# A change to a kernel

A Trainium2 kernel in raw Bass. Each change is traced through the code before it is run; then its result is given, and at the end why.

## The inputs

The reference program's inputs, by name, type and shape:

~~~text
x: float32 [64, 32, 512]
itok_Bx16_0_63: int32 [64, 16]
itok_B_207_1644: int32 [64]
itok_B_0_7: int32 [64]
itok_B_2182_4065: int32 [64]
_lenS: int32 [64]
L0_cond_Wq: float32 [4096, 512]
L0_cond_Wk: float32 [1024, 512]
L0_cond_Wv: float32 [1024, 512]
L0_cond_Wo: float32 [512, 4096]
L0_cond_q_norm_w: float32 [128]
L0_cond_k_norm_w: float32 [128]
L0_cond_k_cache: float32 [64, 32, 8, 128]
L0_cond_v_cache: float32 [64, 32, 8, 128]
L1_cond_W_sess: float32 [8, 32, 64]
L1_cond_b_sess: float32 [8, 64]
L1_cond_W2: float32 [64, 32]
L1_cond_b2: float32 [32]
~~~

## The kernel

This version passes the check below. Parts that the changes do not touch are left out, as marked.

~~~python
import math
from contextlib import ExitStack
import numpy as np
import concourse.bass as bass
from concourse import mybir
F32, F32R = mybir.dt.float32, mybir.dt.float32r
I32, U32 = mybir.dt.int32, mybir.dt.uint32
ALU = mybir.AluOpType
ACT = mybir.ActivationFunctionType
B, S, HID = 64, 32, 512
D, HQ, HK = 128, 32, 8
PAGES, PSIZE, NPP = 64, 32, 16
L = NPP * PSIZE
KEYS = L + S
P = 128
BT = P // S
NT = B // BT
NP = HK // 2
REP = HQ // HK
QH = 2 * REP
CH = HID // P
BLK = L // P
QC, KC, VC = QH * D, 2 * D, 2 * D
WC = QC + KC + VC
ROW = KC + VC
UN = 2 * BT
PU = UN * NT
SCALE = 1.0 / float(np.sqrt(D))
EPS = 1e-6
BIG = float(2.0 ** 101)
HALF = D // 2
N_SESS, MAX_C, HID1, N_SRC = 8, 32, 64, 32
TURN_PARTS = []
# ... lines 34 to 39 left out
ROUND = 1.5 * 2.0 ** 23
PI_DOWN = 3.1415925
C_ID, C_RAMP, C_FREQ, C_IOTA = 0, P, P + L, P + L + HALF
C_TOK = P + 2 * L + HALF
C_PAIR = C_TOK + 1
C_ALL = C_PAIR + NP
def cond_resid_kernel(nc, x, xT, wqkv, wo, norm_w, kv, table, lens, lens_b, sess_c, sess_b, chan, seq,
                      w_sess, b_sess, w2, b2, cst, out):
    ctx = ExitStack()
    with ctx:
        def sb(name, shape, dt=F32):
            return ctx.enter_context(nc.sbuf_tensor(name, shape, dt))
        def sem(name):
            return ctx.enter_context(nc.semaphore(name))
        WH, WL = sb("WH", [P, CH, WC], F32R), sb("WL", [P, CH, WC], F32R)
        WOH, WOL = sb("WOH", [P, QH, HID], F32R), sb("WOL", [P, QH, HID], F32R)
        XR = sb("XR", [P, CH, P])
        XH, XL = sb("XH", [P, CH, P], F32R), sb("XL", [P, CH, P], F32R)
        KV = sb("KV", [P, BT, BLK, ROW])
        KT = sb("KT", [P, 2, 2, KEYS], F32R)
        PB = sb("PB", [P, 2, KEYS])
        PTS = sb("PTS", [P, 2, BLK, P])
        PN = sb("PN", [P, UN, P])
        OTH, OTL = sb("OTH", [P, 2, QH, P], F32R), sb("OTL", [P, 2, QH, P], F32R)
        QTH = [sb(f"QTH{i}", [P, 2, BT, REP, S], F32R) for i in range(2)]
        QTL = [sb(f"QTL{i}", [P, 2, BT, REP, S], F32R) for i in range(2)]
        KN = sb("KN", [P, 2, 2, 2, P], F32R)
        VN = sb("VN", [P, 2, VC])
        STAGE = sb("STAGE", [P, 2, HID])
        QU = sb("QU", [P, 2 * (QC + KC) + REP * D])
        AREAS = [QU[:, i * 1024:(i + 1) * 1024].rearrange("p (c n) -> p c n", c=2) for i in range(3)] + [STAGE[:, :, :]]
        QN, U, V = QU[:, 0:QC + KC], QU[:, QC + KC:2 * (QC + KC)], QU[:, 2 * (QC + KC):]
        MASK = sb("MASK", [P, 2, KEYS])
        ACC = sb("ACC", [P, HID])
        TAB = sb("TAB", [P, 4, D])
        IDENT = sb("IDENT", [P, P])
        RAMP = sb("RAMP", [P, L])
        IDX = sb("IDX", [P, NT * BT * BLK], I32)
        IDXC = sb("IDXC", [P, 2, BT * BLK], U32)
        LENB = sb("LENB", [P, B])
        PAIR = sb("PAIR", [P, NP])
        BIAS, RSUM, RS = sb("BIAS", [P, UN]), sb("RSUM", [P, UN]), sb("RS", [P, UN])
        SS, RV, RSTD = (sb(n, [P, QH + 2]) for n in ("SS", "RV", "RSTD"))
        EXPO = sb("EXPO", [P, REP])
        ANG = PB[:, :, :].rearrange("p i k -> p (i k)")[:, 0:NT * HALF]
        TURNS = PN[:, :, :].rearrange("p u k -> p (u k)")
        SIN = MASK[:, :, :].rearrange("p i k -> p (i k)")[:, 0:NT * HALF]
        TABS = KV[:, :, :, :].rearrange("p b k (c d) -> p (b k) c d", d=D)
        NW = PTS[:, 0, 0:2, :]
        LENP = PTS[:, 1, 0, 0:NT]
        LENI = PTS[:, 1, 1, 0:NT].bitcast(I32)
        LENBI = PTS[:, 1, 2, 0:B].bitcast(I32)
        FREQ = PTS[:, 1, 3, 0:HALF]
        TOK = PTS[:, 1, 3, HALF:HALF + 1]
        KF = KV[:, :, :, :].rearrange("p b k c -> p (b k c)")
        X1 = KF[:, 0:1024].rearrange("p (i n) -> p i n", i=2)
        XM = KF[:, 1024:2048].rearrange("p (i n) -> p i n", i=2)
        HB = KF[:, 2048:4096].rearrange("p (i h n) -> p i h n", i=2, h=2)
        Y = KF[:, 4096:5120].rearrange("p (i n) -> p i n", i=2)
        Z = KF[:, 5120:6144].rearrange("p (i n) -> p i n", i=2)
        WS = QU[:, 0:1024].rearrange("p (t n) -> p t n", t=NT)
        WB = QU[:, 1024:1536].rearrange("p (i h n) -> p i h n", i=2, h=2)
        W2B = QU[:, 1536:1792].rearrange("p (h n) -> p h n", h=2)
        IOTA, BSR = QU[:, 1792:2304], QU[0:B, 2304:2304 + HID1]
        CM, SEQ, BS = QU[:, 2400:2416], QU[:, 2416:2432], QU[:, 2432:2464]
        CHANI, SEQI, SESSC = (QU[:, a:a + NT].bitcast(I32) for a in (2464, 2480, 2496))
        IDXW, SESS = QU[:, 2512:2528].bitcast(U32), QU[0:B, 2528:2529].bitcast(I32)
        ROWS, B2C = QU[:, 2530:2532], QU[:, 2532:2533]
        L1_SESS, L1_PAR = 2 + BT, 1 + 4 * BT
        D_CST = BT + 5
        def bank(name, shape):
            return ctx.enter_context(nc.psum_tensor(name, shape, F32))
        pS = bank("pS", [P, 1024])
        pKT, pPT, pO, pPN = (bank(n, [P, 512]) for n in ("pKT", "pPT", "pO", "pPN"))
        pF = [bank(f"pF{i}", [P, 512]) for i in range(2)]
        SPLIT = KEYS // 2
        pSC = pS[:, :].rearrange("p (i n) -> p i n", i=2)[:, :, 0:SPLIT]
        accd = nc.dram_tensor("accd", (NP + 1, NT, P, HID), F32, kind="Internal").ap()
        tabd = nc.dram_tensor("tabd", (NT, P, 4 * D), F32, kind="Internal").ap()
        d_cst, d_small, d_x0, d_tab, d_xr, d_acc, d_out, d_wo = (
            sem("d_" + n) for n in ("cst", "small", "x0", "tab", "xr", "acc", "out", "wo"))
        d_w = [sem(f"d_w{i}") for i in range(4)]
        d_kv = [sem(f"d_kv{i}") for i in range(BT)]
        d_tabs = [sem(f"d_tabs{i}") for i in range(BT)]
        t_s, t_kt, t_pt, t_pv, t_qkv, t_op, t_qt = (sem("t_" + n) for n in ("s", "kt", "pt", "pv", "qkv", "op", "qt"))
        a_kth, a_pt, a_exp, a_norm, a_oth, a_qkv, a_qth, a_xh, a_wh, a_woh, a_sin = (
            sem("a_" + n) for n in ("kth", "pt", "exp", "norm", "oth", "qkv", "qth", "xh", "wh", "woh", "sin"))
        v_ktl, v_pn, v_max, v_otl, v_rs, v_ss, v_var, v_qn, v_v = (
            sem("v_" + n) for n in ("ktl", "pn", "max", "otl", "rs", "ss", "var", "qn", "v"))
        v_qtl, v_xl, v_wl, v_wol, v_op, v_mask, v_idx, v_angle, v_tabs, v_own = (
            sem("v_" + n) for n in ("qtl", "xl", "wl", "wol", "op", "mask", "idx", "angle", "tabs", "own"))
        g_rstd, g_u, g_rope, g_new = (sem("g_" + n) for n in ("rstd", "u", "rope", "new"))
        v_step, g_step, s_step = (sem(n) for n in ("v_step", "g_step", "s_step"))
        CRED = UN
        e_par, e_sess, e_w, e_b = (sem("e_" + n) for n in ("par", "sess", "w", "b"))
        e_x = [sem(f"e_x{i}") for i in range(2)]
        e_out = [sem(f"e_out{i}") for i in range(2)]
        f_zero, f_idx, f_bt, f_bs, f_xm, f_h, f_gelu, f_y, f_yb, f_m, f_z = (
            sem("f_" + n) for n in ("zero", "idx", "bt", "bs", "xm", "h", "gelu", "y", "yb", "m", "z"))
        block = ctx.enter_context(nc.Block())
        def pairs(e, tile, after):
            def pair(p, T0, nxt):
                tile(p, T0, 0, 0, True, 2, nxt)
                tile(p, T0 + 1, 1, 1, False, 2, nxt)
                with e.Fori(0, (NT - 4) // 2) as i:
                    tile(p, T0 + i * 2 + 2, i * 2 + 2, 0, False, 2, nxt)
                    tile(p, T0 + i * 2 + 3, i * 2 + 3, 1, False, 2, nxt)
                tile(p, T0 + NT - 2, NT - 2, 0, False, 1, nxt)
                tile(p, T0 + NT - 1, NT - 1, 1, False, 0, nxt)
                after(p, T0 + NT, nxt)
            with e.Fori(0, NP - 1) as p:
                pair(p, p * NT, True)
            pair(NP - 1, (NP - 1) * NT, False)
        def done(T, u):
            return T * UN + (u + 1)
        def third(j):
            h0, n = ((QH, 2), (0, REP), (REP, REP))[j]
            return h0, n, slice(h0 * D, (h0 + n) * D)
        PROJ = [[(0, 0, 8)], [(0, 8, 12), (1, 0, 4)], [(1, 4, 12)], [(2, 0, 8)], [(2, 8, 12)], [], [], []]
        PROJ_LAST = [[], [], [(0, 0, 8)], [(0, 8, 12), (1, 0, 4)], [(1, 4, 12)], [(2, 0, 6)], [(2, 6, 12)], []]
        OUTP = [None] * 4 + [(0, 4), (4, 12), (12, 18), (18, 24)]
        OUTP_LAST = [None] * 5 + [(0, 6), (6, 12), (12, 24)]
        PIECES = 6
        AREA = (3, 0, 1, 2, 3, 0)
        PIECE_NO = (0, 0, 0, 0, 1, 1)
        PIECES_OF = [[0], [1], [2, 3], [4], [5], [], [], []]
        HEADS_FIRST = [[0], [1], [], [2], [3], [], [4], []]
        HEADS_SECOND = [[5], [], [6], [7], [], [], [], []]
        def slots_of(j, ahead):
            return (1, 2, 4)[j] if ahead else (3, 4, 6)[j]
        def piece(w, k):
            j, half = divmod(k, 2)
            cols = slice(QC, WC) if j == 0 else third(j)[2]
            return w[:, 2 * half:2 * half + 2, cols]
        def pieces(p, k):
            return p * PIECES + (k + 1)
        def area_count(p, k):
            if AREA[k] in (0, 3):
                return p * 2 + (PIECE_NO[k] + 1)
            return p + 1
        def by_head(ap, n):
            return ap.rearrange("p (h d) -> p h d", h=n)
        def o_turned(dst, u, par):
            b, hk = divmod(u, 2)
            return dst[:, par, hk * REP:(hk + 1) * REP, b * S:(b + 1) * S]
        def q_turned(q, part, j, par):
            if j == 0:
                return KN[:, par, part, :, :]
            return q[par][:, j - 1, :, :, :].rearrange("p b h s -> p h b s")
        def f_turned(j):
            if j == 0:
                return pF[0][:, 0:2 * P].rearrange("p (h n) -> p h n", h=2)
            return pF[0][:, :].rearrange("p (h b s) -> p h b s", h=REP, b=BT)
        @block.sync
        def _(sp):
            sp.dma_start(FREQ, cst[:, C_FREQ:C_FREQ + HALF]).then_inc(d_small, 16)
            sp.dma_start(TOK, cst[:, C_TOK:C_TOK + 1], allow_slow_non_contiguous=True).then_inc(d_small, 16)
            for b in range(BT):
                sp.dma_start(LENI[b * S:(b + 1) * S, :], lens_b[b, :].partition_broadcast(S)).then_inc(d_small, 16)
            def load_tab(t):
                sp.dma_start(TAB[:, :, :], tabd[bass.ds(t, 1)].rearrange("a p (c d) -> p (a c) d", d=D)).then_inc(d_tab, 16)
            def load_x(t):
                sp.dma_start(XR[:, :, :], xT[bass.ds(t, 1)].rearrange("a p c n -> p (a c) n")).then_inc(d_xr, 16)
            def load_w(p, k):
                src = piece(wqkv[bass.ds(p, 1)].rearrange("a p c n -> p (a c) n"), k)
                sp.dma_start(AREAS[AREA[k]], src).then_inc(d_w[AREA[k]], 16)
            def load_wo(p, c):
                src = wo[bass.ds(p, 1), :, 2 * c:2 * c + 2, :].rearrange("a p h n -> p (a h) n")
                sp.dma_start(STAGE[:, :, :], src).then_inc(d_wo, 16)
            def acc_in(p, t):
                sp.dma_start(ACC[:, :], accd[bass.ds(p, 1), bass.ds(t, 1)].rearrange("a b p n -> p (a b n)")).then_inc(d_acc, 16)
            def acc_out(p, T, t):
                sp.wait_ge(v_op, T + 2)
                sp.dma_start(accd[bass.ds(p + 1, 1), bass.ds(t, 1)].rearrange("a b p n -> p (a b n)"), ACC[:, :])\
                    .then_inc(d_out, 16)
                sp.wait_ge(d_out, (T + 1) * 16)
                sp.sem_inc(s_step, 1)
            def l1_parameters():
                sp.wait_ge(f_zero, 1)
                sp.dma_start(IOTA, cst[:, C_IOTA:C_IOTA + L]).then_inc(e_par, 16)
                for b in range(BT):
                    rows = slice(b * S, (b + 1) * S)
                    sp.dma_start(CHANI[rows, :], chan[b, :].partition_broadcast(S)).then_inc(e_par, 16)
                    sp.dma_start(SEQI[rows, :], seq[b, :].partition_broadcast(S)).then_inc(e_par, 16)
                    sp.dma_start(B2C[rows, :], b2, allow_slow_non_contiguous=True).then_inc(e_par, 16)
                    half, odd = divmod(b, 2)
                    sp.dma_start(W2B[odd * HID1:(odd + 1) * HID1, half, b * N_SRC:(b + 1) * N_SRC], w2).then_inc(e_par, 16)
            def l1_tile(t, par, first):
                if not first:
                    sp.wait_ge(f_z, t - 1)
                sp.dma_start(X1[:, par, :], accd[NP, bass.ds(t, 1)].rearrange("a p n -> p (a n)")).then_inc(e_x[par], 16)
            load_x(0)
            for k in range(4):
                load_w(0, k)
            for b in range(BT):
                sp.dma_start(IDX[b * S:(b + 1) * S, :], table[b, :].partition_broadcast(S)).then_inc(d_cst, 16)
            sp.dma_start(PAIR[:, :], cst[:, C_PAIR:C_PAIR + NP]).then_inc(d_cst, 16)
            sp.dma_start(IDENT[:, :], cst[:, C_ID:C_ID + P]).then_inc(d_cst, 16)
            sp.dma_start(RAMP[:, :], cst[:, C_RAMP:C_RAMP + L]).then_inc(d_cst, 16)
            sp.dma_start(NW, norm_w.partition_broadcast(P)).then_inc(d_cst, 16)
# ... lines 240 to 252 left out
            load_wo(0, 0)
            sp.dma_start(accd[0].rearrange("t p n -> (t p) n"), x).then_inc(d_x0, 16)
            sp.wait_ge(d_x0, 16)
            for b in range(1, BT):
                sp.wait_ge(d_tabs[b], 16)
            def tile(p, T, t, par, first, ahead, nxt):
# ... lines 259 to 278 left out
                if ahead == 0 and not nxt:
                    sp.wait_ge(v_qtl, T * 3 + 3)
                    sp.dma_start(SESS, sess_b, allow_slow_non_contiguous=True).then_inc(e_sess, 16)
                    sp.dma_start(ROWS[:, 0:1], cst[:, C_TOK:C_TOK + 1], allow_slow_non_contiguous=True).then_inc(e_sess, 16)
                    for b in range(BT):
                        sp.dma_start(SESSC[b * S:(b + 1) * S, :], sess_c[b, :].partition_broadcast(S)).then_inc(e_sess, 16)
# ... lines 285 to 287 left out
                if ahead == 0:
                    if nxt:
                        sp.wait_ge(v_wl, pieces(p + 1, 1))
                        load_w(p + 1, 5)
                        sp.wait_ge(v_wl, pieces(p + 1, 4))
                        load_wo(p + 1, 0)
                    else:
                        l1_parameters()
                        sp.wait_ge(t_pv, done(T, 1) + CRED)
                        l1_tile(0, 0, True)
                        l1_tile(1, 1, True)
                    acc_out(p, T - 1, t - 1)
                    acc_in(p, t)
            def after(p, T, nxt):
                acc_out(p, T - 1, NT - 1)
            pairs(sp, tile, after)
            def l1_out(t, par):
                sp.wait_ge(f_z, t + 1)
                sp.dma_start(out[bass.ds(t, 1)].rearrange("a p n -> p (a n)"), Z[:, par, :]).then_inc(e_out[par], 16)
            with sp.Fori(0, NT // 2 - 1) as i:
                for par in range(2):
                    l1_out(i * 2 + par, par)
                    l1_tile(i * 2 + (2 + par), par, False)
            for par in range(2):
                l1_out(NT - 2 + par, par)
            for par in range(2):
                sp.wait_ge(e_out[par], NT // 2 * 16)
        @block.gpsimd
        def _(pool):
            def load_kv(T, par, b, blocks):
                if blocks[0] == 0:
                    pool.wait_ge(v_idx, T + 1)
                    pool.wait_ge(t_pv, done(T, 2 * b + 1))
                    pool.sem_inc(g_step, 1)
                for blk in blocks:
                    n = b * BLK + blk
                    nc.gpsimd.indirect_dma_start(
                        out=KV[:, b, blk, :], out_offset=None, in_=kv,
                        in_offset=bass.IndirectOffsetOnAxis(ap=IDXC[:, par, n:n + 1], axis=0)).then_inc(d_kv[b], 16)
            def new_keys(T, u, par, start=False):
                b, hk = divmod(u, 2)
                if u == 0:
                    pool.wait_ge(v_qtl, T * 3 + 1)
                if start and u:
                    pool.wait_ge(v_qtl, T * 3 + 3)
                if not start:
                    pool.wait_ge(t_s, done(T, u - 2))
                pool.sem_inc(g_step, 1)
                nc.gpsimd.tensor_copy(KT[:, u % 2, :, L:KEYS], KN[:, par, :, hk, b * S:(b + 1) * S]).then_inc(g_new, 1)
            def rsqrt(T, j):
                h0, n, _ = third(j)
                pool.wait_ge(v_var, T * 3 + (j + 1))
                nc.gpsimd.tensor_tensor(RSTD[:, h0:h0 + n], RV[:, h0:h0 + n], EXPO[:, 0:n], ALU.pow).then_inc(g_rstd, 1)
            def rope(T, j):
                _, n, cols = third(j)
                u = by_head(U[:, cols], n)
                c = TAB[:, 0 if j else 2, :].unsqueeze(1).to_broadcast([P, n, D])
                pool.wait_ge(d_tab, (T + 1) * 16)
                pool.wait_ge(v_qn, T * 3 + (j + 1))
                nc.gpsimd.tensor_tensor(u, by_head(QN[:, cols], n), c, ALU.mult).then_inc(g_u, 1)
                pool.wait_ge(g_u, T * 3 + (j + 1))
                pool.wait_ge(v_v, T * 3 + (j + 1))
                v = by_head(V[:, 0:n * D], n)
                nc.gpsimd.tensor_tensor(u[:, :, 0:HALF], u[:, :, 0:HALF], v[:, :, HALF:D], ALU.add)
                nc.gpsimd.tensor_tensor(u[:, :, HALF:D], u[:, :, HALF:D], v[:, :, 0:HALF], ALU.add).then_inc(g_rope, 1)
            for b in range(2):
                pool.wait_ge(v_idx, 1)
# ... lines 355 to 363 left out
            def tile(p, T, t, par, first, ahead, nxt):
                for u in range(UN):
# ... lines 366 to 372 left out
                    elif u == 4:
                        pool.wait_ge(f_idx, 1)
                        pool.wait_ge(e_sess, L1_SESS * 16)
                        for k in range(NT):
                            nc.gpsimd.indirect_dma_start(
                                out=WS[:, k, :], out_offset=None, in_=w_sess,
                                in_offset=bass.IndirectOffsetOnAxis(ap=IDXW[:, k:k + 1], axis=0)).then_inc(e_w, 16)
                        nc.gpsimd.indirect_dma_start(
                            out=BSR, out_offset=None, in_=b_sess,
                            in_offset=bass.IndirectOffsetOnAxis(ap=SESS.bitcast(U32), axis=0)).then_inc(e_b, 16)
                    if ahead or nxt:
                        for j in range(3):
# ... lines 385 to 391 left out
            def after(p, T, nxt):
                if nxt:
                    rope(T, 2)
            pairs(pool, tile, after)
        @block.scalar
        def _(act):
            def copy(dst, src, **kw):
                return nc.scalar.activation(dst, src, ACT.Copy, **kw)
            def oth(T, u, par):
                act.wait_ge(t_pv, done(T, u) + CRED)
                copy(o_turned(OTH, u % UN, par if u >= 0 else 1 - par),
                     pO[:, 0:P].rearrange("p (h s) -> p h s", h=REP)).then_inc(a_oth, 1)
            def kth(T, u):
                act.wait_ge(t_kt, done(T, u))
                copy(KT[:, u % 2, 0, 0:L], pKT[:, :]).then_inc(a_kth, 1)
            def pt(T, u):
                act.wait_ge(t_pt, done(T, u))
                copy(PTS[:, u % 2, :, :].rearrange("p k n -> p (k n)"), pPT[:, :]).then_inc(a_pt, 1)
            def exp(T, u):
                act.wait_ge(v_max, done(T, u))
                nc.scalar.activation(PB[:, u % 2, :], PB[:, u % 2, :], ACT.Exp, bias=BIAS[:, u:u + 1], scale=-1.0,
                                     accum_out=RSUM[:, u:u + 1]).then_inc(a_exp, 1)
            def norm(T, u):
                act.wait_ge(v_rs, done(T, u))
                copy(PB[:, u % 2, :], PB[:, u % 2, :], scale=RS[:, u % UN:u % UN + 1]).then_inc(a_norm, 1)
            def projected(T, j, par, start=False, p=None):
                act.wait_ge(t_qkv, T * 3 + (j + 1))
                if p is not None and j < 2:
                    act.wait_ge(v_wl, pieces(p, (3, 5)[j]))
                _, n, cols = third(j)
                ev = copy(QN[:, cols], pF[j % 2][:, 0:n * D])
                if j == 0:
                    if not start:
                        act.wait_ge(t_pv, (T - 1) * UN + CRED)
                    ev = copy(VN[:, par, :], pF[0][:, KC:KC + VC])
                ev.then_inc(a_qkv, 1)
            def qth(T, j, par):
                act.wait_ge(t_qt, T * 3 + (j + 1))
                copy(q_turned(QTH, 0, j, par), f_turned(j)).then_inc(a_qth, 1)
            def xh(T, wait_used=True):
                act.wait_ge(d_xr, (T + 1) * 16)
                if wait_used:
                    act.wait_ge(t_qkv, T * 3)
                copy(XH[:, :, :], XR[:, :, :]).then_inc(a_xh, 1)
            def wh(p, k):
                act.wait_ge(d_w[AREA[k]], area_count(p, k) * 16)
                copy(piece(WH, k), AREAS[AREA[k]]).then_inc(a_wh, 1)
            def woh(p, h):
                act.wait_ge(d_wo, (p * CH + (h // 2 + 1)) * 16)
                copy(WOH[:, h, :], STAGE[:, h % 2, :]).then_inc(a_woh, 1)
            xh(0, False)
            for k in range(4):
                wh(0, k)
            act.wait_ge(v_angle, 1)
            nc.scalar.activation(SIN, ANG, ACT.Sin).then_inc(a_sin, 1)
            act.wait_ge(v_angle, 2)
            nc.scalar.activation(TURNS, TURNS, ACT.Sin).then_inc(a_sin, 1)
            for k in (4, 5):
# ... lines 450 to 457 left out
            def tile(p, T, t, par, first, ahead, nxt):
                for u in range(UN):
# ... lines 460 to 476 left out
                    if first:
                        if u == 0:
                            act.wait_ge(t_op, T + 1)
                        for h in HEADS_FIRST[u]:
                            woh(p, h)
# ... lines 482 to 490 left out
            def after(p, T, nxt):
                oth(T, -3, 0)
                pt(T, -1)
                oth(T, -2, 0)
                if nxt:
                    qth(T, 1, 0)
                oth(T, -1, 0)
                if nxt:
                    xh(T + 1)
                    qth(T, 2, 0)
            pairs(act, tile, after)
            act.wait_ge(f_bt, 1)
            for odd in range(2):
                src = pPT[0:HID1, 0:B].rearrange("p (n o) -> p o n", o=2)[:, odd, :]
                copy(BS[odd * HID1:(odd + 1) * HID1, :], src).then_inc(f_bs, 1)
            act.wait_ge(f_bs, 2)
            act.wait_ge(e_par, L1_PAR * 16)
            def l1_gelu(t, par, half):
                act.wait_ge(f_h, t * 2 + (half + 1))
                nc.scalar.activation(HB[:, par, half, :], pS[:, half * HID:(half + 1) * HID], ACT.Gelu,
                                     bias=BS[:, bass.ds(t * 2 + half, 1)]).then_inc(f_gelu, 1)
            def l1_tile(t, par, first):
                for half in range(2):
                    l1_gelu(t, par, half)
                act.wait_ge(f_y, t + 1)
                nc.scalar.activation(Y[:, par, :], pKT[:, :], ACT.Identity, bias=B2C[:, 0:1]).then_inc(f_yb, 1)
            with act.Fori(0, NT // 2) as i:
                for par in range(2):
                    l1_tile(i * 2 + par, par, False)
        @block.vector
        def _(dve):
            chain = [0]
            def link(ins):
                chain[0] += 1
                ins.then_inc(v_own, 1)
                dve.wait_ge(v_own, chain[0])
            def minus(dst, a, hi):
                return nc.vector.tensor_tensor(dst, a, hi.bitcast(F32), ALU.subtract)
            def mask(T, t, b):
                nc.vector.tensor_scalar(MASK[:, b % 2, 0:L], RAMP[:, :], LENB[:, bass.ds(t * BT + b, 1)], 0.0,
                                        ALU.add, ALU.min).then_inc(v_mask, 1)
            def rows(p, t, par):
                nc.vector.tensor_scalar(IDXC[:, par, :], IDX[:, bass.ds(t * (BT * BLK), BT * BLK)],
                                        PAIR[:, bass.ds(p, 1)], None, ALU.add).then_inc(v_idx, 1)
            def masked(T, u):
                dve.wait_ge(t_s, done(T, u))
                dve.wait_ge(v_mask, T * BT + (u // 2 + 1))
                dve.sem_inc(v_step, 1)
                out, m = (a.rearrange("p (i n) -> p i n", i=2) for a in (PB[:, u % 2, :], MASK[:, u // 2 % 2, :]))
                nc.vector.tensor_tensor_reduce(out=out, in0=pSC, in1=m, scale=-SCALE, scalar=3e38, op0=ALU.add, op1=ALU.min,
                                               accum_out=BIAS[:, u:u + 1]).then_inc(v_max, 1)
            def otl(T, u, par):
                dve.wait_ge(a_oth, done(T, u))
                par = par if u >= 0 else 1 - par
                minus(o_turned(OTL, u % UN, par), pO[:, 0:P].rearrange("p (h s) -> p h s", h=REP),
                      o_turned(OTH, u % UN, par)).then_inc(v_otl, 1)
            def ktl(T, u):
                dve.wait_ge(a_kth, done(T, u))
                minus(KT[:, u % 2, 1, 0:L], pKT[:, :], KT[:, u % 2, 0, 0:L]).then_inc(v_ktl, 1)
            def rs(T, u):
                dve.wait_ge(a_exp, done(T, u))
                nc.vector.reciprocal(RS[:, u:u + 1], RSUM[:, u:u + 1]).then_inc(v_rs, 1)
            def pn(T, u):
                dve.wait_ge(t_pt, done(T, u))
                u %= UN
                b = u // 2
                nc.vector.tensor_copy(PN[b * S:(b + 1) * S, u, :], pPN[0:S, 0:P]).then_inc(v_pn, 1)
            def squares(T, j):
                h0, n, _ = third(j)
                dve.wait_ge(a_qkv, T * 3 + (j + 1))
                for h in range(h0, h0 + n):
                    q = QN[:, h * D:(h + 1) * D]
                    last = nc.vector.tensor_tensor_reduce(out=U[:, h * D:(h + 1) * D], in0=q, in1=q, scale=1.0, scalar=0.0,
                                                          op0=ALU.mult, op1=ALU.add, accum_out=SS[:, h:h + 1])
                last.then_inc(v_ss, 1)
                dve.wait_ge(v_ss, T * 3 + (j + 1))
                nc.vector.tensor_scalar(RV[:, h0:h0 + n], SS[:, h0:h0 + n], 1.0 / D, EPS, ALU.mult, ALU.add).then_inc(v_var, 1)
            def normalise(T, j):
                h0, n, cols = third(j)
                dve.wait_ge(g_rstd, T * 3 + (j + 1))
                q = by_head(QN[:, cols], n)
                nc.vector.tensor_tensor(q, q, RSTD[:, h0:h0 + n].unsqueeze(2).to_broadcast([P, n, D]), ALU.mult).then_inc(v_qn, 1)
                dve.wait_ge(v_qn, T * 3 + (j + 1))
                dve.wait_ge(d_tab, (T + 1) * 16)
                if j:
                    dve.wait_ge(g_rope, T * 3 + j)
                s = TAB[:, 1 if j else 3, :].unsqueeze(1).to_broadcast([P, n, D])
                nc.vector.tensor_tensor(by_head(V[:, 0:n * D], n), q, s, ALU.mult).then_inc(v_v, 1)
            def qtl(T, j, par):
                dve.wait_ge(a_qth, T * 3 + (j + 1))
                minus(q_turned(QTL, 1, j, par), f_turned(j), q_turned(QTH, 0, j, par)).then_inc(v_qtl, 1)
            def xl(T):
                dve.wait_ge(a_xh, T + 1)
                minus(XL[:, :, :], XR[:, :, :], XH[:, :, :]).then_inc(v_xl, 1)
            def wl(p, k):
                dve.wait_ge(a_wh, pieces(p, k))
                minus(piece(WL, k), AREAS[AREA[k]], piece(WH, k)).then_inc(v_wl, 1)
            def wol(p, h):
                dve.wait_ge(a_woh, p * QH + (h + 1))
                minus(WOL[:, h, :], STAGE[:, h % 2, :], WOH[:, h, :]).then_inc(v_wol, 1)
            def add(T):
                dve.wait_ge(d_acc, (T + 1) * 16)
                dve.wait_ge(t_op, T + 2)
                nc.vector.tensor_tensor(ACC[:, :], pF[1][:, :], ACC[:, :], ALU.add).then_inc(v_op, 1)
            link(nc.vector.memset(EXPO[:, :], -0.5))
            dve.sem_inc(v_op, 1)
# ... lines 597 to 647 left out
            def tile(p, T, t, par, first, ahead, nxt):
                last = ahead == 0
                for u in range(UN):
# ... lines 651 to 705 left out
                    if last and not nxt:
# ... lines 707 to 710 left out
                        if u == 3:
                            dve.wait_ge(e_sess, L1_SESS * 16)
                            nc.vector.tensor_scalar(IDXW, SESSC, float(MAX_C), ROWS[:, 0:1], ALU.mult, ALU.add).then_inc(f_idx, 1)
            def after(p, T, nxt):
                otl(T, -3, 0)
                pn(T, -1)
                otl(T, -2, 0)
                if nxt:
                    normalise(T, 2)
                    qtl(T, 1, 0)
                otl(T, -1, 0)
                if nxt:
                    xl(T + 1)
                    qtl(T, 2, 0)
                add(T - 1)
            pairs(dve, tile, after)
            dve.wait_ge(e_par, L1_PAR * 16)
            link(nc.vector.tensor_scalar(CM, CHANI, ROWS[:, 0:1], None, ALU.is_gt))
            link(nc.vector.tensor_copy(SEQ, SEQI))
            dve.wait_ge(e_w, NT * 16)
            def l1_in(t, par, first):
                n = slice(0, HID1)
                if not first:
                    dve.wait_ge(f_h, t * 2 - 2)
                for b in range(BT):
                    half, odd = divmod(b, 2)
                    nc.vector.tensor_copy(WB[b * S:(b + 1) * S, par, half, odd * HID1:(odd + 1) * HID1],
                                          WS[b * S:(b + 1) * S, bass.ds(t, 1), n].rearrange("p a n -> p (a n)"))
                dve.wait_ge(e_x[par], (t // 2 + 1) * 16 if isinstance(t, int) else (t - par) * 8 + 16)
                nc.vector.tensor_scalar(XM[:, par, :], X1[:, par, :], CM[:, bass.ds(t, 1)], None, ALU.mult).then_inc(f_xm, 1)
            def l1_out(t, par, first):
                dve.wait_ge(f_yb, t + 1)
                nc.vector.scalar_tensor_tensor(out=Y[:, par, :], in0=IOTA, scalar=SEQ[:, bass.ds(t, 1)], in1=Y[:, par, :],
                                               op0=ALU.is_lt, op1=ALU.mult).then_inc(f_m, 1)
                dve.wait_ge(f_m, t + 1)
                if not first:
                    dve.wait_ge(e_out[par], (t - par) * 8)
                nc.vector.tensor_tensor(Z[:, par, :], Y[:, par, :], X1[:, par, :], ALU.add).then_inc(f_z, 1)
            l1_in(0, 0, True)
            l1_in(1, 1, True)
            for par in range(2):
                l1_out(par, par, True)
                l1_in(2 + par, par, False)
            with dve.Fori(1, NT // 2 - 1) as i:
                for par in range(2):
                    l1_out(i * 2 + par, par, False)
                    l1_in(i * 2 + (2 + par), par, False)
            for par in range(2):
                l1_out(NT - 2 + par, par, False)
        @block.tensor
        def _(pe):
            mm, turn = nc.tensor.matmul, nc.tensor.transpose
            pe.sem_inc(t_pv, CRED)
            pe.sem_inc(t_op, 1)
            def product(dst, terms, steps, total):
                for i in steps:
                    lh, ll, rh, rl = terms[i // 3]
                    a, b = ((lh, rh), (lh, rl), (ll, rh))[i % 3]
                    last = mm(dst, a, b, start=(i == 0), stop=(i == total - 1))
                return last
            def qkv(T, j, lo, hi, wait_bank, p=None):
                _, _, cols = third(j)
                if j == 0:
# ... lines 774 to 778 left out
                for lo, hi in ((lo, min(hi, half)), (max(lo, half), hi)):
                    if lo < hi:
                        if p is not None and lo in (0, half):
                            pe.wait_ge(v_wl, pieces(p, 2 * j + lo // half))
                        last = product(pF[j % 2][:, :], terms, range(lo, hi), 3 * CH)
                if hi == 3 * CH:
                    last.then_inc(t_qkv, 1)
            def qkv_free(T, j, first):
                if j == 0:
                    pe.wait_ge(v_xl, T + 2)
                    pe.wait_ge(v_qtl, T * 3 + 3)
                if j == 1:
                    pe.wait_ge(v_op, T + 1 if first else T)
                if j == 2:
                    pe.wait_ge(a_qkv, T * 3 + 4)
            def qt(T, j):
                h0, n, _ = third(j)
                pe.wait_ge(g_rope, T * 3 + (j + 1))
                if j == 0:
                    pe.wait_ge(a_qkv, T * 3 + 3)
                else:
                    pe.wait_ge(v_qtl, T * 3 + j)
                for h in range(n):
                    last = turn(pF[0][:, h * P:(h + 1) * P], U[:, (h0 + h) * D:(h0 + h + 1) * D], IDENT[:, :])
                last.then_inc(t_qt, 1)
            def scores(T, u, par):
                b, hk = divmod(u, 2)
                if u < 2:
                    pe.wait_ge(v_qtl, T * 3 + (u + 2))
                pe.wait_ge(v_ktl, done(T, u))
                pe.wait_ge(g_new, done(T, u))
                qh, ql = (q[par][:, hk, b, :, :].rearrange("p h s -> p (h s)") for q in (QTH, QTL))
                for i in range(2):
                    keys = slice(i * SPLIT, (i + 1) * SPLIT)
                    last = product(pSC[:, i, :], [(qh, ql, KT[:, u % 2, 0, keys], KT[:, u % 2, 1, keys])], range(3), 3)
                last.then_inc(t_s, 1)
            def kt(T, u):
                b, hk = divmod(u % UN, 2)
                if hk == 0:
                    pe.wait_ge(d_kv[b], (T + (1 + u // UN)) * (16 * BLK))
                for k in range(BLK):
                    last = turn(pKT[:, k * P:(k + 1) * P], KV[:, b, k, hk * D:(hk + 1) * D], IDENT[:, :])
                last.then_inc(t_kt, 1)
            def pt(T, u, wait_bank):
                pe.wait_ge(a_norm, done(T, u))
                if wait_bank:
                    pe.wait_ge(a_pt, done(T, u - 1))
                    pe.wait_ge(v_pn, done(T, u - 1))
                for k in range(BLK):
                    turn(pPT[:, k * P:(k + 1) * P], PB[:, u % 2, k * P:(k + 1) * P], IDENT[:, :])
                turn(pPN[0:S, 0:P], PB[:, u % 2, L:KEYS], IDENT[:, :]).then_inc(t_pt, 1)
            def pv(T, u, par, wait_bank=True, wait_p=False):
                if wait_p:
                    pe.wait_ge(a_pt, done(T, u))
                    pe.wait_ge(v_pn, done(T, u))
                if wait_bank:
                    pe.wait_ge(v_otl, done(T, u - 1))
                par = par if u >= 0 else 1 - par
                u %= UN
                b, hk = divmod(u, 2)
                for k in range(BLK):
                    mm(pO[:, 0:P], KV[:, b, k, KC + hk * D:KC + (hk + 1) * D], PTS[:, u % 2, k, :], start=(k == 0), stop=False)
                mm(pO[:, 0:P], VN[:, par, hk * D:(hk + 1) * D], PN[:, u, :], start=False, stop=True).then_inc(t_pv, 1)
            def op(T, par, lo, hi):
                terms = [(OTH[:, par, h, :], OTL[:, par, h, :], WOH[:, h, :], WOL[:, h, :]) for h in range(QH)]
                last = product(pF[1][:, :], terms, range(lo, hi), 3 * QH)
                if hi == 3 * QH:
                    last.then_inc(t_op, 1)
            pe.wait_ge(v_xl, 1)
            for j in range(3):
                qkv(0, j, 0, 3 * CH, lambda: pe.wait_ge(a_qkv, 1) if j == 2 else None, p=0)
            pe.wait_ge(d_cst, D_CST * 16)
            kt(0, 0)
            for j in range(3):
                qt(0, j)
            def tile(p, T, t, par, first, ahead, nxt):
                for u in range(UN):
# ... lines 856 to 879 left out
                    if not (first and u < 2):
                        pv(T, u - 2, par, wait_bank=not (first and u == 2))
            def after(p, T, nxt):
                pt(T, -1, True)
                pv(T, -2, 0)
                if nxt:
                    qt(T, 1)
                pv(T, -1, 0, wait_p=True)
                pe.wait_ge(v_otl, T * UN)
                pe.wait_ge(v_op, T)
                op(T - 1, 1, 0, 12)
                if nxt:
                    qt(T, 2)
                op(T - 1, 1, 12, 3 * QH)
            pairs(pe, tile, after)
            pe.wait_ge(e_b, 16)
            turn(pPT[0:B, 0:HID1], BSR, IDENT[0:B, 0:B]).then_inc(f_bt, 1)
            def l1_tile(t, par, first):
                pe.wait_ge(f_xm, t + 1)
                if not first:
                    pe.wait_ge(f_gelu, t * 2)
                for half in range(2):
                    mm(pS[:, half * HID:(half + 1) * HID], WB[:, par, half, :], XM[:, par, :], start=True, stop=True).then_inc(f_h, 1)
                if not first:
                    pe.wait_ge(f_yb, t)
                for half in range(2):
                    pe.wait_ge(f_gelu, t * 2 + (half + 1))
                    last = mm(pKT[:, :], W2B[:, half, :], HB[:, par, half, :], start=(half == 0), stop=(half == 1))
                last.then_inc(f_y, 1)
            l1_tile(0, 0, True)
            l1_tile(1, 1, False)
            with pe.Fori(1, NT // 2) as i:
                for par in range(2):
                    l1_tile(i * 2 + par, par, False)
def kernel(x, itok_Bx16_0_63, itok_B_207_1644, itok_B_0_7, itok_B_2182_4065, _lenS, L0_cond_Wq, L0_cond_Wk, L0_cond_Wv,
           L0_cond_Wo, L0_cond_q_norm_w, L0_cond_k_norm_w, L0_cond_k_cache, L0_cond_v_cache, L1_cond_W_sess,
           L1_cond_b_sess, L1_cond_W2, L1_cond_b2):
    import concourse.bacc as bacc
    from concourse.bass_utils import run_bass_kernel_spmd
    def c(a):
        return np.ascontiguousarray(a)
    def by_pair(w, n):
        return np.asarray(w).reshape(NP, n, CH, P).transpose(0, 3, 2, 1)
    x2 = np.asarray(x).reshape(NT * P, HID)
    caches = [np.asarray(a).reshape(PAGES, PSIZE, NP, 2 * D).transpose(2, 0, 1, 3) for a in (L0_cond_k_cache, L0_cond_v_cache)]
    def by_batch(a):
        return c(np.asarray(a).reshape(NT, BT).T)
    cst = np.zeros((P, C_ALL), np.float32)
    part, keys = np.arange(P), np.arange(L)
    cst[part, C_ID + part] = 1.0
    cst[:, C_RAMP:C_RAMP + L] = -(keys + 0.5) * BIG
    cst[:, C_FREQ:C_FREQ + HALF] = np.float32(1.0) / np.float32(10000.0) ** (np.arange(0, D, 2, dtype=np.float32) / np.float32(D))
    cst[:, C_IOTA:C_IOTA + L] = keys
    cst[:, C_TOK] = part % S
    cst[:, C_PAIR:C_PAIR + NP] = np.arange(NP) * (PAGES * PSIZE)
    arrays = {
        "x": c(x2),
        "xT": c(x2.reshape(NT, P, CH, P).transpose(0, 3, 2, 1)),
        "wqkv": c(np.concatenate([by_pair(L0_cond_Wq, QC), by_pair(L0_cond_Wk, KC), by_pair(L0_cond_Wv, VC)], axis=3)),
        "wo": c(np.asarray(L0_cond_Wo).reshape(HID, NP, QH, D).transpose(1, 3, 2, 0)),
        "norm_w": c(np.stack([np.asarray(L0_cond_q_norm_w), np.asarray(L0_cond_k_norm_w)])),
        "kv": c(np.concatenate(caches, axis=3).reshape(NP * PAGES * PSIZE, ROW)),
        "table": c(np.asarray(itok_Bx16_0_63).reshape(B, BLK, BT).transpose(2, 0, 1).reshape(BT, B * BLK)),
        "lens": c(itok_B_207_1644),
        "lens_b": by_batch(itok_B_207_1644),
        "sess_c": by_batch(itok_B_0_7),
        "sess_b": c(np.asarray(itok_B_0_7).reshape(B, 1)),
        "chan": by_batch(_lenS),
        "seq": by_batch(itok_B_2182_4065),
        "w_sess": c(np.asarray(L1_cond_W_sess).reshape(N_SESS * MAX_C, HID1)),
        "b_sess": c(L1_cond_b_sess),
        "w2": c(L1_cond_W2),
        "b2": c(np.asarray(L1_cond_b2).reshape(N_SRC, 1)),
        "cst": cst,
    }
    nc = bacc.Bacc("TRN2", target_bir_lowering=False, num_devices=1)
    args = [nc.dram_tensor("in_" + n, a.shape, mybir.dt.from_np(a.dtype), kind="ExternalInput").ap() for n, a in arrays.items()]
    out = nc.dram_tensor("out", (NT, P, HID), F32, kind="ExternalOutput").ap()
    cond_resid_kernel(nc, *args, out)
    r = run_bass_kernel_spmd(nc, [{"in_" + n: a for n, a in arrays.items()}], core_ids=[0])
    return r.results[0]["out"].reshape(B, S, HID)
~~~

## The check

Each version is built for the chip and then run in the instruction-level simulator with its race detector on. The run must end, and the outputs must be finite and agree with the reference within bounds. A version can fail by a data race, a semaphore race, a deadlock, NaN or inf, wrong values, a read of memory that it has not written, or a refusal by the build. The simulator fills memory that was never written with NaN and refuses most reads of bytes that still belong to an earlier tile.

## Change 1, to the kernel above

~~~diff
--- before.py
+++ after.py
@@ -92,11 +92,11 @@
         FREQ = PTS[:, 1, 3, 0:HALF]
         TOK = PTS[:, 1, 3, HALF:HALF + 1]
         KF = KV[:, :, :, :].rearrange("p b k c -> p (b k c)")
-        X1 = KF[:, 0:1024].rearrange("p (i n) -> p i n", i=2)
-        XM = KF[:, 1024:2048].rearrange("p (i n) -> p i n", i=2)
-        HB = KF[:, 2048:4096].rearrange("p (i h n) -> p i h n", i=2, h=2)
-        Y = KF[:, 4096:5120].rearrange("p (i n) -> p i n", i=2)
-        Z = KF[:, 5120:6144].rearrange("p (i n) -> p i n", i=2)
+        X1 = KF[:, 0:2048].rearrange("p (i n) -> p i n", i=4)
+        XM = KF[:, 2048:3072].rearrange("p (i n) -> p i n", i=2)
+        HB = KF[:, 3072:5120].rearrange("p (i h n) -> p i h n", i=2, h=2)
+        Y = KF[:, 5120:6144].rearrange("p (i n) -> p i n", i=2)
+        Z = KF[:, 6144:7168].rearrange("p (i n) -> p i n", i=2)
         WS = QU[:, 0:1024].rearrange("p (t n) -> p t n", t=NT)
         WB = QU[:, 1024:1536].rearrange("p (i h n) -> p i h n", i=2, h=2)
         W2B = QU[:, 1536:1792].rearrange("p (h n) -> p h n", h=2)
@@ -112,6 +112,8 @@
         pS = bank("pS", [P, 1024])
         pKT, pPT, pO, pPN = (bank(n, [P, 512]) for n in ("pKT", "pPT", "pO", "pPN"))
         pF = [bank(f"pF{i}", [P, 512]) for i in range(2)]
+        pH = [[pS[:, 0:HID], pS[:, HID:2 * HID]], [pPT[:, :], pO[:, :]]]
+        pY = [pKT, pPN]
         SPLIT = KEYS // 2
         pSC = pS[:, :].rearrange("p (i n) -> p i n", i=2)[:, :, 0:SPLIT]
         accd = nc.dram_tensor("accd", (NP + 1, NT, P, HID), F32, kind="Internal").ap()
@@ -132,7 +134,7 @@
         v_step, g_step, s_step = (sem(n) for n in ("v_step", "g_step", "s_step"))
         CRED = UN
         e_par, e_sess, e_w, e_b = (sem("e_" + n) for n in ("par", "sess", "w", "b"))
-        e_x = [sem(f"e_x{i}") for i in range(2)]
+        e_x = [sem(f"e_x{i}") for i in range(4)]
         e_out = [sem(f"e_out{i}") for i in range(2)]
         f_zero, f_idx, f_bt, f_bs, f_xm, f_h, f_gelu, f_y, f_yb, f_m, f_z = (
             sem("f_" + n) for n in ("zero", "idx", "bt", "bs", "xm", "h", "gelu", "y", "yb", "m", "z"))
@@ -224,10 +226,8 @@
                     sp.dma_start(B2C[rows, :], b2, allow_slow_non_contiguous=True).then_inc(e_par, 16)
                     half, odd = divmod(b, 2)
                     sp.dma_start(W2B[odd * HID1:(odd + 1) * HID1, half, b * N_SRC:(b + 1) * N_SRC], w2).then_inc(e_par, 16)
-            def l1_tile(t, par, first):
-                if not first:
-                    sp.wait_ge(f_z, t - 1)
-                sp.dma_start(X1[:, par, :], accd[NP, bass.ds(t, 1)].rearrange("a p n -> p (a n)")).then_inc(e_x[par], 16)
+            def l1_tile(t, k):
+                sp.dma_start(X1[:, k, :], accd[NP, bass.ds(t, 1)].rearrange("a p n -> p (a n)")).then_inc(e_x[k], 16)
             load_x(0)
             for k in range(4):
                 load_w(0, k)
@@ -294,22 +294,22 @@
                     else:
                         l1_parameters()
                         sp.wait_ge(t_pv, done(T, 1) + CRED)
-                        l1_tile(0, 0, True)
-                        l1_tile(1, 1, True)
+                        for k in range(4):
+                            l1_tile(k, k)
                     acc_out(p, T - 1, t - 1)
                     acc_in(p, t)
             def after(p, T, nxt):
                 acc_out(p, T - 1, NT - 1)
             pairs(sp, tile, after)
-            def l1_out(t, par):
+            def l1_out(t, k):
                 sp.wait_ge(f_z, t + 1)
-                sp.dma_start(out[bass.ds(t, 1)].rearrange("a p n -> p (a n)"), Z[:, par, :]).then_inc(e_out[par], 16)
-            with sp.Fori(0, NT // 2 - 1) as i:
-                for par in range(2):
-                    l1_out(i * 2 + par, par)
-                    l1_tile(i * 2 + (2 + par), par, False)
-            for par in range(2):
-                l1_out(NT - 2 + par, par)
+                sp.dma_start(out[bass.ds(t, 1)].rearrange("a p n -> p (a n)"), Z[:, k % 2, :]).then_inc(e_out[k % 2], 16)
+            with sp.Fori(0, NT // 4 - 1) as i:
+                for k in range(4):
+                    l1_out(i * 4 + k, k)
+                    l1_tile(i * 4 + (4 + k), k)
+            for k in range(4):
+                l1_out(NT - 4 + k, k)
             for par in range(2):
                 sp.wait_ge(e_out[par], NT // 2 * 16)
         @block.gpsimd
@@ -501,22 +501,27 @@
             pairs(act, tile, after)
             act.wait_ge(f_bt, 1)
             for odd in range(2):
-                src = pPT[0:HID1, 0:B].rearrange("p (n o) -> p o n", o=2)[:, odd, :]
+                src = pF[0][0:HID1, 0:B].rearrange("p (n o) -> p o n", o=2)[:, odd, :]
                 copy(BS[odd * HID1:(odd + 1) * HID1, :], src).then_inc(f_bs, 1)
             act.wait_ge(f_bs, 2)
             act.wait_ge(e_par, L1_PAR * 16)
-            def l1_gelu(t, par, half):
-                act.wait_ge(f_h, t * 2 + (half + 1))
-                nc.scalar.activation(HB[:, par, half, :], pS[:, half * HID:(half + 1) * HID], ACT.Gelu,
-                                     bias=BS[:, bass.ds(t * 2 + half, 1)]).then_inc(f_gelu, 1)
-            def l1_tile(t, par, first):
+            def l1_gelu(t, par):
                 for half in range(2):
-                    l1_gelu(t, par, half)
+                    act.wait_ge(f_h, t * 2 + (half + 1))
+                    nc.scalar.activation(HB[:, par, half, :], pH[par][half], ACT.Gelu,
+                                         bias=BS[:, bass.ds(t * 2 + half, 1)]).then_inc(f_gelu, 1)
+            def l1_bias(t, par):
                 act.wait_ge(f_y, t + 1)
-                nc.scalar.activation(Y[:, par, :], pKT[:, :], ACT.Identity, bias=B2C[:, 0:1]).then_inc(f_yb, 1)
-            with act.Fori(0, NT // 2) as i:
-                for par in range(2):
-                    l1_tile(i * 2 + par, par, False)
+                nc.scalar.activation(Y[:, par, :], pY[par][:, :], ACT.Identity, bias=B2C[:, 0:1]).then_inc(f_yb, 1)
+            l1_gelu(0, 0)
+            with act.Fori(0, NT // 4 - 1) as i:
+                for k in range(4):
+                    l1_gelu(i * 4 + (k + 1), (k + 1) % 2)
+                    l1_bias(i * 4 + k, k % 2)
+            for k in range(4):
+                if k < 3:
+                    l1_gelu(NT - 4 + (k + 1), (k + 1) % 2)
+                l1_bias(NT - 4 + k, k % 2)
         @block.vector
         def _(dve):
             chain = [0]
@@ -728,35 +733,38 @@
             link(nc.vector.tensor_scalar(CM, CHANI, ROWS[:, 0:1], None, ALU.is_gt))
             link(nc.vector.tensor_copy(SEQ, SEQI))
             dve.wait_ge(e_w, NT * 16)
-            def l1_in(t, par, first):
-                n = slice(0, HID1)
+            def l1_in(t, k, group, first):
+                par = k % 2
                 if not first:
                     dve.wait_ge(f_h, t * 2 - 2)
                 for b in range(BT):
                     half, odd = divmod(b, 2)
                     nc.vector.tensor_copy(WB[b * S:(b + 1) * S, par, half, odd * HID1:(odd + 1) * HID1],
-                                          WS[b * S:(b + 1) * S, bass.ds(t, 1), n].rearrange("p a n -> p (a n)"))
-                dve.wait_ge(e_x[par], (t // 2 + 1) * 16 if isinstance(t, int) else (t - par) * 8 + 16)
-                nc.vector.tensor_scalar(XM[:, par, :], X1[:, par, :], CM[:, bass.ds(t, 1)], None, ALU.mult).then_inc(f_xm, 1)
-            def l1_out(t, par, first):
+                                          WS[b * S:(b + 1) * S, bass.ds(t, 1), 0:HID1].rearrange("p a n -> p (a n)"))
+                dve.wait_ge(e_x[k], group * 16 + 16)
+                nc.vector.tensor_scalar(XM[:, par, :], X1[:, k, :], CM[:, bass.ds(t, 1)], None, ALU.mult).then_inc(f_xm, 1)
+            def l1_out(t, k, first):
+                par = k % 2
                 dve.wait_ge(f_yb, t + 1)
                 nc.vector.scalar_tensor_tensor(out=Y[:, par, :], in0=IOTA, scalar=SEQ[:, bass.ds(t, 1)], in1=Y[:, par, :],
                                                op0=ALU.is_lt, op1=ALU.mult).then_inc(f_m, 1)
                 dve.wait_ge(f_m, t + 1)
                 if not first:
                     dve.wait_ge(e_out[par], (t - par) * 8)
-                nc.vector.tensor_tensor(Z[:, par, :], Y[:, par, :], X1[:, par, :], ALU.add).then_inc(f_z, 1)
-            l1_in(0, 0, True)
-            l1_in(1, 1, True)
-            for par in range(2):
-                l1_out(par, par, True)
-                l1_in(2 + par, par, False)
-            with dve.Fori(1, NT // 2 - 1) as i:
-                for par in range(2):
-                    l1_out(i * 2 + par, par, False)
-                    l1_in(i * 2 + (2 + par), par, False)
-            for par in range(2):
-                l1_out(NT - 2 + par, par, False)
+                nc.vector.tensor_tensor(Z[:, par, :], Y[:, par, :], X1[:, k, :], ALU.add).then_inc(f_z, 1)
+            for t in range(2):
+                l1_in(t, t, 0, True)
+            for t in range(4):
+                l1_in(t + 2, (t + 2) % 4, (t + 2) // 4, False)
+                l1_out(t, t, t < 2)
+            with dve.Fori(1, NT // 4 - 1) as i:
+                for k in range(4):
+                    l1_in(i * 4 + (k + 2), (k + 2) % 4, i + (k + 2) // 4, False)
+                    l1_out(i * 4 + k, k, False)
+            for k in range(4):
+                if k < 2:
+                    l1_in(NT - 4 + (k + 2), k + 2, NT // 4 - 1, False)
+                l1_out(NT - 4 + k, k, False)
         @block.tensor
         def _(pe):
             mm, turn = nc.tensor.matmul, nc.tensor.transpose
@@ -893,24 +901,32 @@
                 op(T - 1, 1, 12, 3 * QH)
             pairs(pe, tile, after)
             pe.wait_ge(e_b, 16)
-            turn(pPT[0:B, 0:HID1], BSR, IDENT[0:B, 0:B]).then_inc(f_bt, 1)
-            def l1_tile(t, par, first):
+            turn(pF[0][0:B, 0:HID1], BSR, IDENT[0:B, 0:B]).then_inc(f_bt, 1)
+            def l1_hidden(t, par, first):
                 pe.wait_ge(f_xm, t + 1)
                 if not first:
-                    pe.wait_ge(f_gelu, t * 2)
+                    pe.wait_ge(f_gelu, t * 2 - 2)
                 for half in range(2):
-                    mm(pS[:, half * HID:(half + 1) * HID], WB[:, par, half, :], XM[:, par, :], start=True, stop=True).then_inc(f_h, 1)
+                    mm(pH[par][half], WB[:, par, half, :], XM[:, par, :], start=True, stop=True).then_inc(f_h, 1)
+            def l1_sources(t, par, first):
                 if not first:
-                    pe.wait_ge(f_yb, t)
+                    pe.wait_ge(f_yb, t - 1)
                 for half in range(2):
                     pe.wait_ge(f_gelu, t * 2 + (half + 1))
-                    last = mm(pKT[:, :], W2B[:, half, :], HB[:, par, half, :], start=(half == 0), stop=(half == 1))
+                    last = mm(pY[par][:, :], W2B[:, half, :], HB[:, par, half, :], start=(half == 0), stop=(half == 1))
                 last.then_inc(f_y, 1)
-            l1_tile(0, 0, True)
-            l1_tile(1, 1, False)
-            with pe.Fori(1, NT // 2) as i:
-                for par in range(2):
-                    l1_tile(i * 2 + par, par, False)
+            l1_hidden(0, 0, True)
+            for t in range(4):
+                l1_hidden(t + 1, (t + 1) % 2, t == 0)
+                l1_sources(t, t % 2, t < 2)
+            with pe.Fori(1, NT // 4 - 1) as i:
+                for k in range(4):
+                    l1_hidden(i * 4 + (k + 1), (k + 1) % 2, False)
+                    l1_sources(i * 4 + k, k % 2, False)
+            for k in range(4):
+                if k < 3:
+                    l1_hidden(NT - 4 + (k + 1), (k + 1) % 2, False)
+                l1_sources(NT - 4 + k, k % 2, False)
 def kernel(x, itok_Bx16_0_63, itok_B_207_1644, itok_B_0_7, itok_B_2182_4065, _lenS, L0_cond_Wq, L0_cond_Wk, L0_cond_Wv,
            L0_cond_Wo, L0_cond_q_norm_w, L0_cond_k_norm_w, L0_cond_k_cache, L0_cond_v_cache, L1_cond_W_sess,
            L1_cond_b_sess, L1_cond_W2, L1_cond_b2):
~~~

### Trace

1. The diff, hunk by hunk.
- KF views: X1 has four slots at columns 0:2048. XM moves to 2048:3072, HB to 3072:5120, Y to 5120:6144 and Z to 6144:7168.
- `pH` (pS halves for par 0, pPT and pO for par 1) and `pY` (pKT, pPN) are new bank lists.
- `e_x` becomes four semaphores.
- Sync: `l1_tile(t, k)` loses its `f_z` wait. Four loads are issued early, and the loop goes by groups of four.
- Scalar: the BS source is pF[0]. Gelu and bias are split, with gelu one tile ahead.
- Vector: `l1_in(t+2)` now precedes `l1_out(t)`. Its waits use `e_x[k]` and `group`.
- Tensor: the b_sess transpose goes to pF[0]. `l1_hidden(t+1)` runs before `l1_sources(t)`.

2. KF space. KV per partition is 4·4·512 = 8192 floats, 2048 per b, so 7168 fits. X1 fills exactly b = 0. Can the early loads hit live KV? Sync waits `t_pv, done(T, 1) + CRED`, so both units of b = 0 of the last tile have finished pv, and their kt transposes came earlier on the chain. No later gather exists for b = 0 in the last tile as far as the printed lines show. XM, HB, Y and Z are first written after the pairs. DVE's `after` has `otl(T, -1, 0)`, which waits `a_oth`, which waits the last `t_pv`, so b = 1..3 are free.

3. Source of the early loads: accd[NP, 0..3], at t = 15. Each `acc_out` ends with `sp.wait_ge(d_out, (T + 1) * 16)`, and tiles 0..3 are many trips back. Tile 4 onward is loaded after `after`, which drains the last store.

4. PSUM banks. pS takes two banks and the six others one each, eight in all, so every matmul output is one bank.
- pPT: the last `pv(T, -1, 0, wait_p=True)` waits `a_pt` and `v_pn` for all units, which also frees pPN.
- pO: `pe.wait_ge(v_otl, T * UN)` covers the last DVE read, itself after `a_oth`.
- pKT: `scores` waited `v_ktl`.
- pF[0]: `scores` at u = 1 waited `v_qtl, T * 3 + 3` of the last tile, so ACT's and DVE's reads are over. The bias transpose is [64, 64] and ACT reads it after `f_bt`.

These close.

5. X1 slots and `e_x`. Is slot 0 reloaded too soon? In sync's loop `l1_out(t)` waits `f_z >= t + 1` and then `l1_tile(t + 4)` goes into the same slot; the Z add of t was the last reader. For t = 4 DVE waits `e_x[0] >= 1*16+16 = 32`; for t = 13, group 3, `e_x[1] >= 64`; for t = 15, `e_x[3] >= 64`. Each has four increments of 16, one in flight at a time, so no other increment can meet a wait.

6. Coverage. DVE: in 0,1; then in 2..5 with out 0..3; Fori(1, 3) gives in 6..13 with out 4..11; the tail gives in 14, 15 and out 12..15. PE: hidden 0..4, loop 5..12, tail 13..15; sources 0..15. ACT: gelu 0, loop gelu 1..12 with bias 0..11, tail gelu 13..15 with bias 12..15. Sync: loads 4..15, outs 0..15. Counts agree.

7. Deadlock? DVE in(4) waits the load after `f_z >= 1`, and out(0) is earlier on DVE. hidden(t+1) needs in(t+1), which DVE issues before out(t−1). sources(t) needs gelu(t), which ACT issues before bias(t). gelu(t+1) needs hidden(t+1), which PE issues before sources(t). No cycle.

8. WB, XM: in(t) waits `f_h >= 2t − 2`, which is hidden(t−2) complete. pH: hidden(t) waits `f_gelu >= 2t − 2`, gelu(t−2) complete. pY: sources(t) waits `f_yb >= t − 1`, bias(t−2) complete. HB: gelu(t+1) overwrites what sources(t−1) read, and ACT's earlier bias(t−1) waited `f_y >= t`. Z: out(t) waits `e_out[par] >= (t − par)*8`; t = 13 gives 96, six outs 1..11 on that semaphore. All sound.

9. Y. ACT's bias(t) writes Y[par]; DVE's out(t−2) rewrites and reads the same Y[par]. Neither `l1_bias` nor `l1_sources` waits `f_m` or `f_z`. What orders them? In the old code DVE issued out(t−2) before in(t), and bias(t) followed `f_xm >= t + 1` through hidden, gelu and sources. Now in(t) is issued before out(t−2), so that chain no longer covers it.

10. A middle trip, t = 6. DVE order: in(6), out(4), in(7), out(5). PE runs hidden(7) before sources(6), and hidden(7) waits `f_xm >= 8`, set by in(7) after out(4). So bias(6), after `f_y >= 7`, follows out(4). The cover comes from hidden(t+1). At t = 14: hidden(15) waits `f_xm >= 16`, from in(15), which follows out(12). Covered.

11. The last trip, t = 15. PE's tail has `if k < 3` around hidden, so sources(15) has no hidden(16) in front. Its waits are `f_yb >= 14` and `f_gelu >= 31, 32`. gelu(15) follows hidden(15), which follows in(15). DVE's tail: in(14), out(12), in(15), out(13), out(14), out(15). in(15) is before out(13). Does another path reach out(13)? bias(14) on ACT follows sources(14), which follows hidden(15), again only in(15). `f_yb >= 14` is bias(13), which is what out(13) waits for, not its end. ACT and PE wait nothing from `f_z`, `f_m` or `e_out`. So bias(15), writing Y[:, 1, :], is unordered with out(13)'s mask (read and write of Y[:, 1, :]) and with its Z add, which reads it.

12. out(13) may be held further by `e_out[1] >= 96`, a DMA completion, while PE and ACT do not see that hold. If bias(15) lands first, tile 13 takes tile 15's values. The Trainium skill's big-picture page says engines run in parallel and are ordered only through semaphores, so nothing else closes this.

13. Weighing. Space, banks, counts and deadlock close. The fault is the Y slot of tile 15 against out(13), lost when l1_in moved ahead of l1_out and not covered on the final trip. The missing order is there on every schedule, while wrong values depend on timing. A data race on Y is the forecast.

Verdict before the run: it fails with a data race (chance of passing: 5 in 100).

### Result

The version failed with a data race.

~~~text
RaceCondition: Single-core race (core 0)
WRITE(KV) without proper synchronization with prior op READ(KV) which is DVE instruction #5787, but this WRITE is only synchronized with DVE instructions through #5785.
Prior Instruction I-7015 : DVE TensorTensor wait:S[e_out1]>=96 out=[dt.float32@KV_set+6656:[[8192, 128], [1, 512]]] in=[dt.float32@KV_set+5632:[[8192, 128], [1, 512]], dt.float32@KV_set+512:[[8192, 128], [1, 512]]] op=AluOpType.add  update:S[f_z]++1
Current Instruction I-4147 : ACT Activation wait:S[f_y]>=16 out=[dt.float32@KV_set+5632:[[8192, 128], [1, 512]]] in=[dt.float32@pPN_set:[[512, 128], [1, 512]], dt.float32@QU_set+2532:[[3072, 128], [1, 1]], 1, 0] func=ActivationFunctionType.Identity  update:S[f_yb]++1
~~~

## Trying a fix

Step 11 found this fault. I-4147, waiting `S[f_y]>=16`, is bias(15), writing Y slot 1 at 5632. I-7015, DVE #5787, waiting `S[e_out1]>=96`, is out(13)'s Z add, reading it. Synchronization reaches only #5785, the XM product of in(15). ACT must wait for out(13).

~~~diff
--- before.py
+++ after.py
@@ -522,4 +522,6 @@
                 if k < 3:
                     l1_gelu(NT - 4 + (k + 1), (k + 1) % 2)
+                if k == 3:
+                    act.wait_ge(f_z, NT - 2)
                 l1_bias(NT - 4 + k, k % 2)
         @block.vector
~~~

`f_z >= 14` counts out(0) to out(13), so bias(15) follows both the mask and the Z add. Earlier tiles keep the cover of hidden(t+1). Out(13) needs only bias(13), in(15) and the store of tile 11, none of which needs bias(15), so no cycle forms. Out(14)'s later increment follows the counted ones on DVE. A fault hidden in the last two outputs is the small remaining risk. Chance of passing: 94 in 100.

The patched version passed the check.

The run confirms that the wait removes the reported race and that no further fault shows in the simulator; the patched version was not run on a chip. The patch cures the fault, giving up only the possible overlap of bias(15) with out(13). Issuing out(13) before in(15) in DVE's tail is another place to mend (not run). That #5785 is the XM product is inferred from DVE's order; the message does not name it.

## Why change 1 failed

The passing kernel issued `l1_out(t - 2)` before `l1_in(t)` on DVE, so the wait for `f_xm` in PE's `l1_tile` put the old reads and writes of the Y slot ahead of the matmuls, and so ahead of ACT's new write.

The rule comes from the code and the Trainium skill's architecture overview: engines run in parallel and only semaphores order them. A chip can be harmed too, depending on timing: if `e_out[1]` holds out(13) until bias(15) has written the slot, it would use tile 15's values (not run).

The trace in hindsight. Steps 10 and 11 decided it, and both hold: `l1_hidden(t + 1)` covers the slot up to t = 14, and `if k < 3` removes that cover on the final trip. The passing run fits this, since the patched version adds its wait for the last tile alone.

The space check of step 2 and the bank check of step 4 rest partly on left-out tile bodies; the patched version keeps those choices and passes in the simulator. The replaced values of tile 13 in step 12 were not run.

To carry over. When a software pipeline moves a producer step ahead of a consumer on one engine, check each reused slot whose protection ran through that order, and check the final trip separately, where the look-ahead step that restored the order is missing.
